# A change to a kernel

A Trainium2 kernel in Tile. Each change is traced through the code before it is run; then its result is given, and at the end why.

## The inputs

From the reference program:

~~~python
kernel_name = 'mk_xattn_seq_d4_seqx_r4_2b202d'
~~~

The reference program's inputs, by name, type and shape:

~~~text
x: float32 [4, 1024, 256]
ctx_1024: float32 [4, 77, 256]
fside_Bx16xSxS2_0: float32 [4, 16, 1024, 77]
mask_Bx16xSxS2_bk0: bool [4, 16, 1024, 77]
L0_xattn_w_qkv: float32 [256, 768]
L0_xattn_b_qkv: float32 [768]
L0_xattn_w_ckv: float32 [256, 512]
L0_xattn_b_ckv: float32 [512]
L0_xattn_g1: float32 [256]
L0_xattn_be1: float32 [256]
L0_xattn_g2: float32 [256]
L0_xattn_be2: float32 [256]
L0_xattn_gf: float32 [256]
L0_xattn_bf: float32 [256]
L0_xattn_w1: float32 [256, 1024]
L0_xattn_b1: float32 [1024]
L0_xattn_w2: float32 [1024, 256]
L0_xattn_b2: float32 [256]
L1_xattn_norm_w: float32 [256]
L1_xattn_Wq: float32 [256, 256]
L1_xattn_Wkv: float32 [256, 512]
L1_xattn_Wqf: float32 [16, 16]
L1_xattn_Wkf: float32 [16, 16]
L1_xattn_Wwin: float32 [256, 512]
L1_xattn_Wout: float32 [512, 256]
L2_xattn_Wq: float32 [256, 256]
L2_xattn_bq: float32 [256]
L2_xattn_Wk: float32 [256, 256]
L2_xattn_bk: float32 [256]
L2_xattn_Wv: float32 [256, 256]
L2_xattn_bv: float32 [256]
L2_xattn_Wo: float32 [256, 256]
L2_xattn_bo: float32 [256]
L2_xattn_gamma: float32 [256]
L2_xattn_beta: float32 [256]
L3_xattn_wq: float32 [256, 1024]
L3_xattn_wk: float32 [256, 1024]
L3_xattn_wv: float32 [256, 1024]
L3_xattn_wo: float32 [1024, 256]
L3_xattn_norm_w: float32 [256]
~~~

## The kernel

This version passes the check below. Parts that the changes do not touch are left out, as marked.

~~~python
from contextlib import ExitStack
import numpy as np
import concourse.bass as bass
import concourse.tile as tile
from concourse import mybir
from concourse.masks import make_identity
from concourse._compat import with_exitstack
F32 = mybir.dt.float32
U8 = mybir.dt.uint8
BF16 = mybir.dt.bfloat16
AF = mybir.ActivationFunctionType
ALU = mybir.AluOpType
AX = mybir.AxisListType
P = 128
NB, T, D, S = 4, 1024, 256, 77
H, DH, FF = 16, 16, 1024
NT = T // P
HP = 32
HH = H // 2
WIN = 64
HK = H * S
VW, VX = DH + 1, HP - DH - 1
NEG = -1.0e30
SC = 0.25
@with_exitstack
def tile_xattn_seq(ctx: ExitStack, tc: tile.TileContext, d: dict, out: bass.AP):
    nc = tc.nc
    cpool = ctx.enter_context(tc.tile_pool(name="const", bufs=1))
    wpool = ctx.enter_context(tc.tile_pool(name="weights", bufs=1))
    small = ctx.enter_context(tc.tile_pool(name="small", bufs=2))
    first = ExitStack()
    work = first.enter_context(tc.tile_pool(name="work", bufs=2))
    big = ctx.enter_context(tc.tile_pool(name="big", bufs=2, space=bass.MemoryType.PSUM))
    sm = ctx.enter_context(tc.tile_pool(name="sm", bufs=3, space=bass.MemoryType.PSUM))
# ... lines 35 to 54 left out
    def load_ctx(b):
        ct = small.tile([S, D], F32, name="ct", tag="sT")
        nc.sync.dma_start(out=ct, in_=d["ctx_1024"][b])
        pt = sm.tile([P, 2, S], F32, name="pt", tag="sm")
        for c in range(2):
            nc.tensor.transpose(pt[:, c, :], ct[:, c * P : (c + 1) * P], ident[:S, :S])
        nc.vector.tensor_copy(ctxT[:, b], pt)
    def load_plain(w_sb, w_dram):
        nc.sync.dma_start(out=w_sb, in_=w_dram.rearrange("(c p) n -> p c n", p=P))
    def load_padded(w_sb, w_dram):
        st = small.tile([P, 2, D], F32, name="st", tag="sT")
        load_plain(st, w_dram)
        nc.gpsimd.memset(w_sb, 0.0)
        nc.gpsimd.tensor_copy(
            w_sb.rearrange("p c (h r) -> p c h r", r=HP)[:, :, :, 0:DH],
            st.rearrange("p c (h r) -> p c h r", r=DH),
# ... lines 71 to 84 left out
    nc.gpsimd.memset(low, NEG)
# ... lines 86 to 88 left out
    nc.vector.tensor_reduce(
        onecol, ident.rearrange("p (j r) -> p j r", r=HP)[:, :, DH], axis=AX.X, op=ALU.add
# ... lines 91 to 109 left out
    qks = [work.tile([P, 2, T + S], F32, name=f"qk{i}", tag=f"qk{i}", bufs=1) for i in range(3)]
# ... lines 111 to 124 left out
    ctn = work.tile([S, NB - 1, D], F32, name="ctn", tag="hT", bufs=3)
    nc.sync.dma_start(out=ctn, in_=d["ctx_1024"][1:NB].rearrange("b s e -> s b e"))
# ... lines 127 to 129 left out
    for i, key in enumerate(("L2_Wv_t", "L2_Wk_t")):
# ... lines 131 to 139 left out
    for b in range(2, NB):
        load_x(b)
    load3("wq", work, "y", bufs=1)
    def other_contexts():
        for b in range(1, NB):
            pt = sm.tile([P, 2, S], F32, name="pt", tag="sm")
            for c in range(2):
                nc.tensor.transpose(pt[:, c, :], ctn[:, b - 1, c * P : c * P + P], ident[:S, :S])
            nc.vector.tensor_copy(ctxT[:, b], pt)
# ... lines 149 to 152 left out
        ffw[1] = wpool.tile([P, 2, FF], F32, name="w1", tag="s3")
        load_plain(ffw[1], d["L0_xattn_w1"])
    def load_w2():
        row_tile("b2", "r5", d["L0_xattn_b2"])
        ffw[2] = wpool.tile([P, 8, D], F32, name="w2", tag="s4")
        load_plain(ffw[2], d["L0_xattn_w2"])
    load_cols_of(
        ("L0_xattn_gf", 2), ("L0_xattn_bf", 2), ("L0_xattn_b1", 8), ("L1_xattn_norm_w", 2),
        ("L2_xattn_bq", 2), ("L3_xattn_norm_w", 2),
    )
# ... lines 163 to 169 stand in the diff
    mpart = [work.tile([P, 4, 4, 3], F32, name=f"mpart{i}", tag=f"mpart{i}", bufs=1) for i in range(2)]
    vas = [work.tile([P, NT, HH * VW + VX], F32, name=f"va{i}", tag=f"va{i}", bufs=1) for i in range(2)]
    vcs = [work.tile([S, H * VW + VX], F32, name=f"vc{i}", tag=f"vc{i}", bufs=1) for i in range(2)]
    def first_constants():
        clear(qks[0])
        for m in mpart:
            nc.gpsimd.memset(m, NEG)
        nc.gpsimd.tensor_copy(identb, ident)
        nc.gpsimd.memset(maskd, 0.0)
        nc.gpsimd.affine_select(
            out=maskd, in_=maskd, compare_op=ALU.is_ge, fill=NEG, base=0,
# ... lines 181 to 186 left out
    def head_masks():
        nc.gpsimd.memset(hsel, 1.0)
        nc.gpsimd.affine_select(
            out=hsel, in_=hsel, compare_op=ALU.is_ge, fill=0.0, base=0,
            pattern=[[-DH, HH]], channel_multiplier=1,
        )
        nc.gpsimd.affine_select(
            out=hsel, in_=hsel, compare_op=ALU.is_ge, fill=0.0, base=DH - 1,
            pattern=[[DH, HH]], channel_multiplier=-1,
        )
        nc.vector.tensor_reduce(
            hsel4, hsel.rearrange("p (g e) -> p e g", e=4), axis=AX.X, op=ALU.add
        )
    def later_constants():
        clear(qks[1])
        yield
        clear(qks[2])
        yield
        nc.gpsimd.memset(maskw, 0.0)
        nc.gpsimd.affine_select(
            out=maskw, in_=maskw, compare_op=ALU.is_ge, fill=NEG, base=WIN,
            pattern=[[0, 2], [-1, P + WIN]], channel_multiplier=1,
        )
        nc.gpsimd.affine_select(
# ... lines 211 to 218 stand in the diff
        v = v[..., 0:n]
        names = "p t (h r) -> p t h r" if len(v.shape) == 3 else "p (h r) -> p h r"
        return v.rearrange(names, r=VW)[..., 0:DH]
    def inv_std(rs, mv, eps, rms):
        if rms:
            nc.gpsimd.tensor_tensor(rs, mv[:, :, 0], mv[:, :, 0], ALU.mult)
            nc.gpsimd.tensor_tensor(rs, rs, mv[:, :, 1], ALU.add)
            nc.gpsimd.tensor_scalar_add(rs, rs, eps)
        else:
            nc.gpsimd.tensor_scalar_add(rs, mv[:, :, 1], eps)
        nc.gpsimd.tensor_tensor(rs, rs, nhalf, ALU.pow)
    def stats_job(res, src_of, eps, rms):
        st = small.tile([P, NT, 6], F32, name="st6", tag="st6")
        mv = small.tile([P, NT, 2], F32, name="mv", tag="mv", bufs=3)
        rs = small.tile([P, NT], F32, name="rs", tag="rs", bufs=3)
# ... lines 234 to 245 left out
    def normed(dst, src, mv, rs, t):
        if mv is None:
            nc.vector.tensor_scalar(dst, src, rs[:, t : t + 1], None, ALU.mult)
        else:
            nc.vector.tensor_scalar(
                dst, src, mv[:, t, 0:1], rs[:, t : t + 1], ALU.subtract, ALU.mult
            )
    def to_features(xT, src_of, mv, rs, g, be):
        for q in range(2):
            xn = []
            for t in range(4 * q, 4 * q + 4):
# ... lines 257 to 259 left out
                xt = small.tile([P, D], F32, name="xn", tag="xn", bufs=4)
# ... lines 261 to 264 left out
            for c in range(2):
                pt = sm.tile([P, 4, P], F32, name="ptx", tag="sm")
                for i in range(4):
                    nc.tensor.transpose(pt[:, i, :], xn[i][:, c * P : (c + 1) * P], ident)
                dst = xT[:, c, 512 * q : 512 * q + 512]
                src = pt.rearrange("p i n -> p (i n)")
                if g is None:
                    nc.vector.tensor_copy(dst, src)
                elif be is None:
                    nc.vector.tensor_scalar(dst, src, g[:, c : c + 1], None, ALU.mult)
                else:
                    nc.vector.tensor_scalar(
                        dst, src, g[:, c : c + 1], be[:, c : c + 1], ALU.mult, ALU.add
                    )
                yield None
    def project_eight(st, w, half, xT, bias, n):
        for q in range(T // n):
            pp = sm.tile([P, n], F32, name="pp", tag="sm")
            for c in range(2):
                mm(
                    pp, w[:, c, P * half : P * half + P], xT[:, c, n * q : n * q + n],
                    start=(c == 0), stop=(c == 1),
                )
            o = st[:, n * q : n * q + n]
            if bias is None:
                nc.scalar.copy(o, pp)
            else:
                nc.scalar.activation(o, pp, AF.Identity, bias=bias, scale=1.0)
            yield
    def spread(dst, st, g):
        for j in range(4):
            r = slice(64 * g + DH * j, 64 * g + DH * j + DH)
            nc.sync.dma_start(out=dst[HP * j : HP * j + DH], in_=st[r, :])
    def stage():
        return [
            work.tile([P, NT, P], F32, name="st8", tag="lw", bufs=4).rearrange("p t n -> p (t n)")
            for _ in range(2)
        ]
    def project_values(dst, xT, w, col0, brow):
        for q in range(4):
            pv = sm.tile([P, 2, P], F32, name="ppv", tag="sm")
            for i in range(2):
                t = 2 * q + i
                for c in range(2):
                    mm(
                        pv[:, i, :], xT[:, c, P * t : P * t + P], w[:, c, col0 : col0 + P],
# ... lines 311 to 313 left out
            i4 = pv.rearrange("p t (h r) -> p t h r", r=DH)
            if brow is None:
                nc.vector.tensor_copy(o, i4)
            else:
                bb = brow[:, col0 : col0 + P].rearrange("p (h r) -> p h r", r=DH)
                nc.vector.tensor_tensor(
                    o, i4, bb.unsqueeze(1).to_broadcast([P, 2, HH, DH]), ALU.add
                )
            yield
    def context_values(b, w, brow):
# ... lines 324 to 327 left out
        i3 = pv.rearrange("p (h r) -> p h r", r=DH)
        if brow is None:
            nc.vector.tensor_copy(heads_of(v), i3)
        else:
            nc.vector.tensor_tensor(
                heads_of(v), i3, brow[:S].rearrange("p (h r) -> p h r", r=DH), ALU.add
            )
        return v
    def normalise(pv, dst_of, eps):
        n = pv.shape[1]
        rec = small.tile([P, n], F32, name="rec", tag="rec", bufs=4)
# ... lines 339 to 346 left out
    class Job:
        def __init__(self, gen, n, a=0.0, b=1.0, rest=False, us=0.0):
            self.gen, self.n, self.a, self.b, self.did, self.rest = gen, n, a, b, 0, rest
            self.us = us
        def late(self, share):
            want = self.n * min(1.0, max(0.0, (share - self.a) / (self.b - self.a)))
            return want - self.did
        def piece(self):
            self.did += 1
            return next(self.gen, StopIteration) is not StopIteration
        def run(self, share):
            while self.late(share) > 1e-6:
                if not self.piece():
                    break
        def end(self):
            self.run(1.0)
            if self.rest:
                for _ in self.gen:
                    pass
# ... lines 366 to 375 left out
    def fill(share, jobs, until):
        while True:
            due = [(j.late(share) * j.us, -i) for i, j in enumerate(jobs) if j.us and j.did < j.n]
# ... lines 379 to 391 left out
    def burst(parts):
        rows = [it.matmuls(p, ps) for it, p, ps in parts]
# ... lines 394 to 398 left out
        for it, p, ps in parts:
            it.take(p, ps)
    def pair_tile():
        return big.tile([P, 2, 512], F32, name="ps", tag="big")
    def step(items, jobs):
# ... lines 404 to 415 left out
        work = sum(j.n * j.us for j in jobs)
        if work:
            reads = [0.3 + n * (0.1 + c / 455.0) - f / 600.0 for *_, n, c, f in bursts]
            lo, hi = -3.0, 30.0
            for _ in range(40):
                more = (lo + hi) / 2
                if sum(max(0.0, r + more) for r in reads) > work:
# ... lines 423 to 428 left out
        total, at, left = sum(needs), 0.0, 0.0
# ... lines 430 to 445 left out
    def maxima_into(qT, q0, m):
# ... lines 447 to 450 left out
        nc.vector.tensor_tensor(qs, pm.rearrange("p i n -> p (i n)"), qs, ALU.add)
    def extra_of(m):
        return m.rearrange("p i (j r) -> p i j r", r=HP)[:, :, :, DH]
    def settle(pv, dst_of, eps, then=None):
        sT = small.tile([P, 512], F32, name="sT", tag="sT")
        nc.scalar.copy(sT, pv)
        def rest():
            pt = sm.tile([P, 4, 4, HP], F32, name="pt4", tag="sm")
            for i in range(4):
                nc.tensor.transpose(
                    pt[:, i].rearrange("p j r -> p (j r)"), sT[:, P * i : P * i + P], ident
                )
            rec = small.tile([P, 4, 4], F32, name="rec4", tag="rec4")
            if eps is None:
                nc.vector.reciprocal(rec, pt[:, :, :, DH])
            else:
                nc.vector.tensor_scalar(rec, pt[:, :, :, DH], eps, None, ALU.add)
                nc.vector.reciprocal(rec, rec)
            nc.vector.tensor_tensor(
                dst_of, pt[:, :, :, 0:DH], rec.unsqueeze(3).to_broadcast([P, 4, 4, DH]), ALU.mult
            )
            if then:
                then()
        defer(1, rest)
    sums_in = {}
    class Max0:
        def __init__(self, u, segs, last):
            self.u, self.segs, self.last, self.own = u, segs, last, None
            if isinstance(segs, int):
                self.own = segs
                self.segs = [
                    (t, 0, S + P * t, S + P * t + P) for t in range(4 * segs, 4 * segs + 4)
                ]
            self.cols = sum(k1 - k0 for _, _, k0, k1 in self.segs)
        def matmuls(self, p, ps):
            u = self.u
            heads = tuple(enumerate((2 * p, 2 * p + 1)))
            rounds, o = [], 0
            for t, _, k0, k1 in self.segs:
                qs = slice(P * t, P * t + P)
                rounds.append([
                    ((ps[:, i, o : o + k1 - k0], u["qT"][rows_of(j), qs],
                      u["kT"][rows_of(j), k0:k1]), dict(start=(o == 0), stop=True))
# ... lines 494 to 496 left out
            if self.own is not None:
                rounds.append([
                    ((ps[:, i], identb, maskd.rearrange("p k n -> p (k n)")),
                     dict(start=False, stop=True))
                    for i in range(2)
                ])
            return rounds
        def take(self, p, ps):
            o = 0
            if self.own is not None:
                nc.vector.tensor_reduce(
                    mpart[self.own][:, :, 2 * p : 2 * p + 2, 0].rearrange("p t j -> p j t"),
                    ps.rearrange("p j (t n) -> p j t n", n=P), axis=AX.X, op=ALU.max,
                )
            for t, ci, k0, k1 in self.segs if self.own is None else ():
                bl, i = divmod(t, 4)
                w = k1 - k0
                nc.vector.tensor_reduce(
                    mpart[bl][:, i, 2 * p : 2 * p + 2, ci], ps[:, :, o : o + w],
                    axis=AX.X, op=ALU.max,
                )
                o += w
            if self.last is not None and p:
                u, bl = self.u, self.last
                m = mrow[bl]
                nc.vector.tensor_reduce(
                    extra_of(m), mpart[bl], axis=AX.X, op=ALU.max, negate=True
                )
                def into():
                    maxima_into(u["qT"], 512 * bl, m)
                    u["maxed"].add(bl)
# ... lines 528 to 533 left out
    def maxima0(u):
        return [Max0(u, segs, {4: 0, 10: 1}.get(i)) for i, segs in enumerate(MAX0)]
    class Sum0:
        def __init__(self, u, bl, kts, last):
            self.u, self.bl, self.kts, self.last = u, bl, kts, last
# ... lines 539 to 547 left out
        def matmuls(self, p, ps):
            u, n, rounds = self.u, self.n, []
            assert self.bl in u["maxed"]
            for kt, a, q, w in self.places():
                k0 = 0 if kt < 0 else S + P * kt
                q += 512 * self.bl
                rounds.append([
                    ((ps[:n, i, a : a + w], u["kT"][rows_of(j), k0 : k0 + n],
                      u["qT"][rows_of(j), q : q + w]), {})
                    for i, j in enumerate((2 * p, 2 * p + 1))
                ])
            return rounds
        def take(self, p, ps):
            if self.pe is None:
                self.pe = work.tile([P, 4, 512], F32, name="pe", tag="pe")
            o, n, k = self.lo, self.n, len(self.kts)
            pp = self.pe[:, 2 * p : 2 * p + 2]
            nc.scalar.activation(pp[:n, :, o:512], ps[:n, :, o:512], AF.Exp, scale=SC)
# ... lines 566 to 571 left out
        def sums(self):
            u, bl, n = self.u, self.bl, self.n
            quad = u["quad"]
            if self.kts[0] < 0:
                sums_in[0] = pvp.tile([P, 512], F32, name="pv0", tag="pv")
            pv = sums_in[0]
            for kt, a, q, w in self.places():
                for j in range(4):
                    if kt < 0:
                        lv = u["vc"][:, VW * (4 * quad + j) :]
                    else:
                        lv = u["va"][:, kt, VW * (4 * (quad % 2) + j) :]
                    mm(
                        pv[rows_of(j), q : q + w], lv[:, 0:HP], self.pe[:n, j, a : a + w],
# ... lines 586 to 592 stand in the diff
                    nc.gpsimd.tensor_tensor(xh, xh, ao.rearrange("p t j r -> p t (j r)"), ALU.add)
                settle(pv, ao, None, add)
    def weights0(u):
        return [
            Sum0(u, bl, kts, kts == (4 * bl + 2,)) for bl in range(2)
            for kts in ((-1,), *((kt,) for kt in range(4 * bl + 1)), (4 * bl + 1, 4 * bl + 3), (4 * bl + 2,))
        ]
    shared = {}
    made = []
    def new_unit(b, quad):
        qk = qks[len(made) % 3]
        made.append(quad)
        nc.sync.dma_start(
            out=qk[DH::HP, 0, 0:T].rearrange("p (i n) -> p i n", n=P),
            in_=zrow.unsqueeze(1).to_broadcast([4, NT, P]),
        )
        return dict(b=b, quad=quad, qT=qk[:, 0, :], kT=qk[:, 1, :], maxed=set())
    def heads0(b, half, dst):
        def begin(quad):
            u = dst[0, b, quad] = new_unit(b, quad)
            u["va"], u["vc"] = vas[half], vcs[b % 2]
            spread(u["kT"][:, 0:S], shared["kc", b][:, half, :], quad % 2)
            return u["qT"], u["kT"][:, S:]
        sts = stage()
        to = begin(2 * half)
        xT = shared["xT0", b]
        for k in range(2):
            yield from project_eight(
                sts[k], wqk0[:, k], half, xT, bqk0[:, 2 * k + half : 2 * k + half + 1], D
            )
            spread(to[k][:, 0:T], sts[k], 0)
        to = begin(2 * half + 1)
        for k in range(2):
            spread(to[k][:, 0:T], sts[k], 1)
        yield
    def stats0(b):
        res = shared["st0", b] = []
        yield from stats_job(res, lambda t: xs[b][:, t, :], 1e-5, False)
    def features0(b):
        xT = shared["xT0", b] = work.tile([P, 2, T], F32, name="xT0", tag="xT")
        mv, rs = shared["st0", b]
        yield from to_features(
            xT, lambda t: xs[b][:, t, :], mv, rs, cols["L0_xattn_g1"], cols["L0_xattn_be1"]
        )
    def values0(b, half):
        yield from project_values(vas[half], shared["xT0", b], wv0, P * half, rows["bv0"])
    def context0(b):
# ... lines 640 to 646 left out
        kc = shared["kc", b] = work.tile([P, 2, S], F32, name="kc", tag="kc", bufs=1)
        nc.vector.tensor_tensor(
            kc, pk, bck0.unsqueeze(2).to_broadcast([P, 2, S]), ALU.add
# ... lines 650 to 653 left out
    def ffn_norms(b):
        x = xs[b]
        y = shared["y", b] = work.tile([P, NT, D], F32, name="y", tag="y", bufs=1)
        res = []
        yield from stats_job(res, lambda t: x[:, t, :], 1e-5, False)
        mv, rs = res
        for t in range(NT):
            normed(y[:, t, :], x[:, t, :], mv, rs, t)
            nc.gpsimd.tensor_tensor(y[:, t, :], y[:, t, :], rows["g2"], ALU.mult)
            nc.gpsimd.tensor_tensor(y[:, t, :], y[:, t, :], rows["be2"], ALU.add)
            yield
        res = shared["sty", b] = []
        yield from stats_job(res, lambda t: y[:, t, :], 1e-5, False)
    def ffn_features(b):
        y = shared["y", b]
        yT = shared["yT", b] = work.tile([P, 2, T], F32, name="yT", tag="xT")
        mv, rs = shared["sty", b]
        yield from to_features(
            yT, lambda t: y[:, t, :], mv, rs, cols["L0_xattn_gf"], cols["L0_xattn_bf"]
        )
    def ffn(b):
        x, yT = xs[b], shared["yT", b]
        hs = {}
        for q in range(5):
            for half in range(2):
                if q < 4:
                    h = hs[q, half] = work.tile([P, 4, D], F32, name="hT", tag="hT", bufs=3)
                    for f in range(4):
                        ph = sm.tile([P, D], F32, name="ph", tag="sm")
                        fs = slice(P * (4 * half + f), P * (4 * half + f + 1))
                        for c in range(2):
                            mm(
                                ph, ffw[1][:, c, fs], yT[:, c, D * q : D * q + D],
                                start=(c == 0), stop=(c == 1),
                            )
                        nc.vector.tensor_scalar(
                            h[:, f, :], ph,
                            cols["L0_xattn_b1"][:, 4 * half + f : 4 * half + f + 1], None, ALU.add,
                        )
                        if half and f == 3:
                            for k in range(2):
                                nc.scalar.activation(hs[q, k], hs[q, k], AF.Gelu)
                        yield
                if q and half == 0:
                    h2 = [hs.pop((q - 1, k)) for k in range(2)]
                    for i in range(2):
                        xq = x[:, 2 * q - 2 + i, :]
                        n = D if whole else P
                        for a in range(0, D, n):
                            po = sm.tile([P, n], F32, name="po", tag="sm")
                            for f in range(8):
                                mm(
                                    po, h2[f // 4][:, f % 4, P * i : P * i + P],
                                    ffw[2][:, f, a : a + n], start=(f == 0), stop=(f == 7),
                                )
                            nc.vector.tensor_tensor(xq[:, a : a + n], po, xq[:, a : a + n], ALU.add)
                            if a + n == D:
                                nc.gpsimd.tensor_tensor(xq, xq, rows["b2"], ALU.add)
                            for _ in range(n // 64):
                                yield
    NS = NB * S
# ... lines 715 to 718 left out
    HALF, DIAG = HH * S * P, S * P + DH
# ... lines 720 to 740 left out
    def values2():
# ... lines 742 to 748 left out
        for b in range(NB):
# ... lines 750 to 754 left out
            for e in range(2):
                to = kept_v[b, e].rearrange("(j x) -> j x", x=DIAG)[:, 0 : S * P]
                nc.sync.dma_start(
                    out=to.rearrange("j (s p) -> s j p", p=P)[:, :, 0:DH],
                    in_=v[:, P * e : P * e + P].rearrange("s (j r) -> s j r", r=DH),
                )
            yield
    def keys2():
        for o in range(2):
            pk = of_contexts(l2["Wk"], o)
            for e in range(4):
                k = place(3, NS)
                nc.vector.tensor_scalar(
                    k, pk, cols["L2_xattn_bk"][:, o : o + 1], hsel4[:, e : e + 1],
                    ALU.add, ALU.mult,
# ... lines 770 to 792 left out
    def heads3(key):
        kv = shared[key] = [
            work.tile([P, 3, NS], F32, name="kv3", tag="hT", bufs=3) for _ in range(3)
# ... lines 796 to 799 left out
    def keys3():
        for f in range(8):
            for c in range(2):
                pg = [sm.tile([P, NS], F32, name="pg", tag="sm") for _ in range(2)]
                for e in range(2):
                    r = slice(64 * e, 64 * e + 64)
                    mm(
                        pg[e], l3["wq"][r, f, P * c : P * c + P], shared["wk"][f // 3][r, f % 3, :],
# ... lines 808 to 814 left out
    def folded3():
        two = [slice(0, 64), slice(64, P)]
        yield from folded(
# ... lines 818 to 825 left out
    l1 = {}
    def load_wout():
        l1["wout"] = wpool.tile([P, 4, D], F32, name="wout", tag="s7")
        load_plain(l1["wout"], d["L1_xattn_Wout"])
    def feature_weights():
        wf = small.tile([DH, 2, 4, HP], F32, name="wf", tag="sT")
        nc.gpsimd.memset(wf, 0.0)
        for i, key in enumerate(("L1_Wkf_t", "L1_Wqf_t")):
            for j in range(4):
                nc.sync.dma_start(out=wf[:, i, j, 0:DH], in_=d[key])
# ... lines 836 to 840 left out
        l1["wf"] = cpool.tile([P, P], F32, name="wfd")
        nc.gpsimd.memset(l1["wf"], 0.0)
        for j in range(4):
            nc.vector.tensor_copy(l1["wf"][rows_of(j), rows_of(j)], pf[rows_of(j), rows_of(j)])
        yield
    def load1():
        w = plain_pair("w1q")
        l1["wq"], l1["wwk"] = w[:, 0], w[:, 1]
        w = wpool.tile([P, 2048], F32, name="w1v", tag="s2")
        l1["wk"] = w[:, 0:1024].rearrange("p (c n) -> p c n", c=2)
        l1["wv"] = w[:, 1024:1536].rearrange("p (c n) -> p c n", c=2)
        l1["wwv"] = w[:, 1536:2048].rearrange("p (c n) -> p c n", c=2)
        load_padded(l1["wk"], d["L1_xattn_Wkv"][:, 0:256])
        load_plain(l1["wq"], d["L1_xattn_Wq"])
        load_plain(l1["wwk"], d["L1_xattn_Wwin"][:, 0:256])
        load_plain(l1["wv"], d["L1_xattn_Wkv"][:, 256:512])
        load_plain(l1["wwv"], d["L1_xattn_Wwin"][:, 256:512])
    class Max1:
        cols = 384
        def __init__(self, u, w):
            self.u, self.w = u, w
        def matmuls(self, p, ps):
            u, w = self.u, self.w
            rounds = []
            for i in range(2):
                t = 2 * w + i
                cuts = ((P * t - WIN, P * t + P, 0),) if t else ((0, WIN, 0), (0, P, WIN))
                for k0, k1, o in cuts:
                    rounds.append([
                        ((ps[:, e, 256 * i + o : 256 * i + o + k1 - k0],
                          u["qT"][rows_of(j), P * t : P * t + P], u["kT"][rows_of(j), k0:k1]),
# ... lines 872 to 892 stand in the diff
                    u["maxed"].add(bl)
                defer(1, into)
    def head_cols(u, key, bl):
        quad = u["quad"]
        return shared[key, u["b"], quad // 2][:, 4 * bl : 4 * bl + 4, 64 * (quad % 2) :][
            :, :, 0:64
        ].rearrange("p t (j r) -> p t j r", r=DH)
    class Lin1:
        cols = 512
        def __init__(self, u, bl):
            self.u, self.bl, self.pe = u, bl, None
        def matmuls(self, p, ps):
            u = self.u
            q = slice(512 * self.bl, 512 * self.bl + 512)
            return [[
                ((ps[:S, i, :], shared["kf", u["b"]][rows_of(j), u["quad"], :], u["qT"][rows_of(j), q]), {})
                for i, j in enumerate((2 * p, 2 * p + 1))
            ]]
        def take(self, p, ps):
            if self.pe is None:
                self.pe = work.tile([P, 4, 512], F32, name="pel", tag="pe")
            nc.scalar.activation(
                self.pe[:S, 2 * p : 2 * p + 2, :], ps[:S], AF.Square, bias=1.0, scale=0.5
# ... lines 916 to 925 left out
    class Win1:
# ... lines 927 to 929 left out
        def matmuls(self, p, ps):
            u, rounds = self.u, []
            assert {self.w // 2, min(1, (self.w + 1) // 2)} <= u["maxed"]
            for i in range(2):
                k0 = P * (2 * self.w + i)
                rounds.append([
                    ((ps[:, e, 256 * i : 256 * i + P + WIN], u["kT"][rows_of(j), k0 : k0 + P],
                      u["qT"][rows_of(j), k0 : k0 + P + WIN]), {})
                    for e, j in enumerate((2 * p, 2 * p + 1))
                ])
            return rounds
        def take(self, p, ps):
            if self.pe is None:
                self.pe = work.tile([P, 4, 2, 256], F32, name="pew", tag="pe")
            pp = self.pe[:, 2 * p : 2 * p + 2]
            nc.scalar.activation(
                pp[:, :, :, 0 : P + WIN],
                ps.rearrange("p j (i n) -> p j i n", i=2)[:, :, :, 0 : P + WIN], AF.Exp, scale=SC,
# ... lines 948 to 953 left out
            nc.gpsimd.affine_select(
                out=pf[:, :, WIN : P + WIN], in_=pf[:, :, WIN : P + WIN],
# ... lines 956 to 958 left out
        def sums(self):
# ... lines 960 to 964 left out
            def add(kt, o, cut, first):
# ... lines 966 to 972 left out
            for i in range(2):
                o = P * ((2 * w + i) % 4)
                add(2 * w + i, o, slice(0, min(P + WIN, 512 - o)), o == 0)
            if w == 1:
                keep = u["edge"] = work.tile([P, 4, WIN], F32, name="edge", tag="edge")
                nc.gpsimd.tensor_copy(keep, self.pe[:, :, 1, P : P + WIN])
            if w == 2:
                for j in range(4):
                    mm(
                        pv[rows_of(j), 0:WIN],
# ... lines 983 to 987 left out
    def weights1(u):
        if (u["b"], u["quad"]) == (NB - 1, 2):
            w = wpool.tile([P, 2048], F32, name="lw3", tag="s1")
            w = w.rearrange("p (k t n) -> p k t n", k=2, n=P)
            shared["lin", NB - 1, 1], shared["win", NB - 1, 1] = w[:, 0], w[:, 1]
        elif u["quad"] % 2 == 0:
            for key in ("lin", "win"):
                shared[key, u["b"], u["quad"] // 2] = work.tile(
                    [P, NT, P], F32, name=key, tag="lw", bufs=4
                )
        return [Lin1(u, 0), Win1(u, 0), Win1(u, 1), Lin1(u, 1), Win1(u, 2), Win1(u, 3)]
    def heads1(b, half, dst):
        def begin(quad):
            u = dst[1, b, quad] = new_unit(b, quad)
            u["va"], u["vc"] = vas[half], vcs[b % 2]
            return u["qT"], u["kT"]
        if b == 0:
            sts = shared["st8", 0, half]
        else:
# ... lines 1007 to 1017 stand in the diff
        yield
    def stats1(b):
        res = shared["st1", b] = []
        yield from stats_job(res, lambda t: xs[b][:, t, :], 1e-6, True)
    def features1(b):
        xT = shared["xT1", b] = work.tile([P, 2, T], F32, name="xT1", tag="xT")
        rs = shared["st1", b][1]
        yield from to_features(
            xT, lambda t: xs[b][:, t, :], None, rs, cols["L1_xattn_norm_w"], None
        )
    def values1(b, half):
        yield from project_values(vas[half], shared["xT1", b], l1["wwv"], P * half, None)
    def context1(b):
        pk = sm.tile([P, 4, S], F32, name="pk1", tag="sm")
        for g in range(4):
            for c in range(2):
                mm(
                    pk[:, g, :], l1["wk"][:, c, P * g : P * g + P], ctxT[:, b, c, :],
                    start=(c == 0), stop=(c == 1),
                )
        kx = work.tile([P, 4, S], F32, name="kx", tag="kx", bufs=1)
        nc.vector.tensor_copy(kx, pk)
        yield
        context_values(b, l1["wv"], None)
        yield
        pk = sm.tile([P, 4, S], F32, name="pkf", tag="sm")
        mm(pk.rearrange("p g s -> p (g s)"), l1["wf"], kx.rearrange("p g s -> p (g s)"))
        kf = work.tile([P, 4, S], F32, name="kf", tag="kf")
        nc.vector.tensor_copy(kf, pk)
        shared["kf", b] = kf
        yield
    def combine1(b, half):
        x = xs[b]
        lin, win = shared["lin", b, half], shared["win", b, half]
        for q in range(4):
            pt = sm.tile([P, 4, P], F32, name="ptc", tag="sm")
            for i in range(2):
                for k, src in enumerate((lin, win)):
                    nc.tensor.transpose(pt[:, 2 * i + k, :], src[:, 2 * q + i, :], ident)
            ct = small.tile([P, 4, P], F32, name="cT", tag="sT")
            nc.scalar.copy(ct, pt)
            yield
            yield
            po = sm.tile([P, 2, D], F32, name="po1", tag="sm")
            for i in range(2):
                for k in range(2):
                    mm(
                        po[:, i, :], ct[:, 2 * i + k, :], l1["wout"][:, 2 * k + half, :],
                        start=(k == 0), stop=(k == 1),
                    )
            xq = x[:, 2 * q : 2 * q + 2, :]
            nc.vector.tensor_tensor(xq, po, xq, ALU.add)
            yield
# ... lines 1071 to 1074 left out
    def turned(s, group, pT):
        n = min(4, NC - 4 * group)
        ps = sm.tile([P, 4, P], F32, name="psT", tag="sm")
        for k in range(n):
            c = 4 * group + k
            nc.tensor.transpose(ps[:, k, :], s[:, P * c : P * c + P], ident)
        nc.scalar.copy(pT[:, 4 * group : 4 * group + n, :], ps[:, 0:n, :])
    def new_scores():
        s = late.tile([P, P * NC], F32, name="s", tag="s", bufs=4)
        nc.gpsimd.memset(s[:, HK:], 0.0)
        return s
    def load2():
        w = wpool.tile([P, 2, 2, D], F32, name="w2q", tag="s3")
        for i, key in enumerate(("L2_Wq_t", "L2_Wo_t")):
# ... lines 1089 to 1121 left out
    def prep2(b):
        x = xs[b]
        xT = late.tile([P, 2, T], F32, name="xT2", tag="xT")
        yield from to_features(xT, lambda i: x[:, i, :], None, None, None, None)
        qT = late.tile([P, 2, T], F32, name="qT2", tag="gs")
# ... lines 1127 to 1148 left out
    def slot2(i, tiles, at, gap2):
# ... lines 1150 to 1163 left out
        if a:
            for o in range(2):
                ps = pair_tile()
# ... lines 1167 to 1237 left out
    def features3(b):
        xT = shared["xT3", b] = late.tile([P, 2, T], F32, name="xT3", tag="xT")
# ... lines 1240 to 1251 left out
    def slot3(i, tiles, at, gap2):
        a, p2 = None, tiles.get(i - 2)
        if i < NB * NT:
            b, t = divmod(i, NT)
            a = tiles[i] = dict(b=b, t=t)
            G, _ = shared["b3", b]
            xT = shared["xT3", b]
            s = a["s"] = new_scores()
            m = small.tile([P, H], F32, name="m3", tag="m16")
        if p2:
            pT = late.tile([P, NC, P], F32, name="pT", tag="pT", bufs=3)
        for o in range(2):
            if p2:
                turned(p2["s"], o, pT)
            if a:
                ps = pair_tile()
                for e in range(2):
                    k0 = (2 * o + e) * 4 * S
                    for c in range(2):
                        mm(
                            ps[:, e, 0 : 4 * S], xT[:, c, P * t : P * t + P],
                            G[:, c, k0 : k0 + 4 * S], start=(c == 0), stop=(c == 1),
                        )
                pv = ps[:, :, 0 : 4 * S].rearrange("p i (h s) -> p i h s", s=S)
                mo = m[:, HH * o : HH * o + HH].rearrange("p (i h) -> p i h", i=2)
                nc.vector.tensor_reduce(mo, pv, axis=AX.X, op=ALU.max)
                nc.vector.tensor_tensor(
                    s[:, HH * S * o : HH * S * (o + 1)].rearrange("p (i h s) -> p i h s", i=2, s=S),
                    pv, mo.unsqueeze(3).to_broadcast([P, 2, 4, S]), ALU.subtract,
# ... lines 1281 to 1284 left out
        if a:
            nc.scalar.activation(s[:, 0:HK], s[:, 0:HK], AF.Exp)
            s3 = s[:, 0:HK].rearrange("p (h k) -> p h k", k=S)
            den = small.tile([P, H], F32, name="den", tag="den")
            nc.vector.tensor_reduce(den, s3, axis=AX.X, op=ALU.add)
            nc.vector.reciprocal(den, den)
            nc.gpsimd.tensor_tensor(
                s3, s3, den.unsqueeze(2).to_broadcast([P, H, S]), ALU.mult
            )
        if p2:
# ... lines 1295 to 1300 left out
            nc.vector.tensor_tensor(xt, po, xt, ALU.add)
# ... lines 1302 to 1308 left out
    units = {}
    live = {}
    def keep(key, gen):
        if key not in live:
            live[key] = gen()
        return live[key]
    def jobs0(b, quad):
        j = []
        if quad % 2 == 0:
            a = 0.4 if (b, quad) == (0, 0) else 0.0
            j.append(Job(keep(("h0", b, quad // 2), None), 1, a, a + 0.01, True))
        if (b, quad) in ((0, 0), (0, 2), (1, 0)):
            more_places()
        if b == 0 and quad == 0:
            j.append(Job(later_constants(), 3, 0.0, 0.4))
            j.append(Job(keep("c00", None), 1, 0.1, 0.2, us=0.85))
# ... lines 1325 to 1335 left out
        if (b, quad) in ((1, 0), (1, 1)):
            j.append(Job(keep("f3", folded3), 15 - 6 * quad, 0.0, 1.0, quad == 1, us=0.85))
        if quad == 0 and b + 1 < NB:
            j.append(Job(stats0(b + 1), 8, 0.3 if b == 0 else 0.0, 1.0))
        if quad == 1:
            j.append(Job(values0(b, 1), 4, 0.15, 0.95, us=0.85))
            j.append(Job(keep(("h0", b, 1), lambda: heads0(b, 1, units)), 8, 0.0, 0.85, us=0.85))
            if b:
                j.append(Job(ffn_norms(b - 1), 24, 0.2, 1.0))
        if quad == 2:
            if b:
                j.append(Job(ffn_features(b - 1), 8, 0.0, 0.35))
            if b + 1 < NB:
                j.append(Job(features0(b + 1), 8, 0.62, 1.0))
            else:
                j.append(Job(stats1(0), 8, 0.0, 0.5))
                j.append(Job(features1(0), 8, 0.62, 1.0))
        if quad == 3:
            if b + 1 < NB:
                j.append(Job(values0(b + 1, 0), 4, 0.15, 0.9, us=0.85))
                j.append(Job(context0(b + 1), 2, 0.0, 0.4, us=0.9))
                j.append(Job(keep(("h0", b + 1, 0), lambda: heads0(b + 1, 0, units)), 8, 0.15, 0.85, us=0.85))
            else:
                j.append(Job(context1(0), 3, 0.3, 0.5))
                j.append(Job(values1(0, 0), 4, 0.4, 0.95, us=0.85))
                j.append(Job(keep(("h1", 0, 0), lambda: heads1(0, 0, units)), 4, 0.45, 0.85, us=1.7))
        for fb, n, a, last in (
            (b - 1, 15, 0.4, 0) if quad == 2 else (b - 1, 11, 0.0, 0) if quad == 3 else
            (b - 2, 24, 0.0, 0) if quad == 0 else (b - 2, 14, 0.0, 1),
        ):
            if fb >= 0:
                j.append(Job(keep(("ffn", fb), lambda: ffn(fb)), n, a, 0.97, last, us=0.85))
        return j
# ... lines 1369 to 1401 stand in the diff
        for t in ts:
            out.append((ms.pop(0) if ms and not isinstance(t, Lin1) else None, t))
        return out + [(m, None) for m in ms]
    run(stats0(0))
    first_constants()
    head_masks()
    next(keep("c00", lambda: context0(0)))
    run(features0(0))
    run4 = keep(("h0", 0, 0), lambda: heads0(0, 0, units))
    for _ in range(8):
        next(run4)
    prev = []
    for b in range(NB):
        for quad in range(4):
# ... lines 1416 to 1427 left out
            u = units[0, b, quad]
            step(pair_up(maxima0(u), prev), jobs0(b, quad))
            prev = weights0(u)
    shared["st8", 0, 1] = stage()
    whole.append(True)
    for b in range(NB):
        for quad in range(4):
            u = units[1, b, quad]
            step(pair_up([Max1(u, w) for w in range(4)], prev), jobs1(b, quad))
            prev = weights1(u)
            if (b, quad) == (1, 1):
# ... lines 1439 to 1445 stand in the diff
    late = ctx.enter_context(tc.tile_pool(name="late", bufs=2))
    kb = shared["k2"] = late.tile([P, 2, 4, NB, S], F32, name="kb", tag="kb", bufs=1)
    nc.sync.dma_start(out=kb.rearrange("p o h b s -> p o h (b s)"), in_=kept_k)
    load_sides(0)
    run(loads2(0))
    run(prep2(0))
    def slots(slot, lag, jobs_of, ending=None):
        tiles = {}
        for i0 in range(0, NB * NT, NT):
            jobs = jobs_of(i0 // NT)
# ... lines 1456 to 1464 left out
        def rest():
            for i in range(NB * NT, NB * NT + lag):
# ... lines 1467 to 1469 left out
    def jobs2(b):
        j = []
        if b == 0:
            j.append(Job(combine1(NB - 1, 1), 12, 0.0, 0.45, True))
        if b + 1 < NB:
            j.append(Job(loads2(b + 1), 1, 0.4, 0.41))
            j.append(Job(prep2(b + 1), 12, 0.1, 0.95, True))
        if 0 < b < NB:
            j.append(Job(norm2(b - 1), 16, 0.45, 1.0))
        if b == NB - 1:
# ... lines 1480 to 1483 left out
    def jobs3(b):
        j = []
        if b == 0:
            j.append(Job(norm2(NB - 1), 16, 0.15, 1.0))
        if b + 1 < NB:
# ... lines 1489 to 1493 left out
def kernel(**inputs):
    import concourse.bacc as bacc
    from concourse.bass_utils import run_bass_kernel_spmd
# ... lines 1497 to 1499 left out
    a["fside_t"] = fside.transpose(0, 2, 1, 3).reshape(NB, T, HK)
    a["mask_t"] = mask.transpose(0, 2, 1, 3).reshape(NB, T, HK)
    for k in ("Wkf", "Wqf"):
        a[f"L1_{k}_t"] = a.pop(f"L1_xattn_{k}").T
    for k in ("Wq", "Wk", "Wv", "Wo"):
        a[f"L2_{k}_t"] = a.pop(f"L2_xattn_{k}").T
    a["L3_wq"] = a.pop("L3_xattn_wq").T
# ... lines 1507 to 1514 left out
    out = nc.dram_tensor("out", (NB, T, D), F32, kind="ExternalOutput").ap()
# ... lines 1516 to 1519 left out
~~~

## The check

Each version is built for the chip and then run in the instruction-level simulator with its race detector on. The run must end, and the outputs must be finite and agree with the reference within bounds. A version can fail by a data race, a semaphore race, a deadlock, NaN or inf, wrong values, a read of memory that it has not written, or a refusal by the build. The simulator fills memory that was never written with NaN and refuses most reads of bytes that still belong to an earlier tile. Tile gives a tile its slot at its first write; tiles of one tag take their slots in the order in which the code first writes them, while other ready work may be reordered; a deadlock over slots is found when the kernel is built. The race detector takes semaphore waits and drains, with what follows from them, as order. Queue order serves between TensorE's matmuls and transposes, except in the row-tile case below; on another engine it does not order a compute instruction's write after an earlier compute instruction's read, whatever the distance. It also counts as data races, when nothing orders them, two engines on one PSUM bank and 32-partition quadrant, reads included; two matmuls from different row tiles of one tiling mode into one bank and quadrant; and two Pool instructions in which different Q7 cores both read or both write the same 16 partitions, the cores being counted from each operand's start partition. A wait on an engine's compute instruction covers its earlier compute instructions. Most reads of SBUF or PSUM bytes last written under another tensor's name are refused, padding included.

## Change 1, to the kernel above

~~~diff
--- before.py
+++ after.py
@@ -163,7 +163,6 @@
     identb = cpool.tile([P, P], BF16, name="identb")
     maskd = work.tile([P, 4, P], BF16, name="maskd", tag="maskd", bufs=1)
     maskw = work.tile([P, 2, P + WIN], BF16, name="maskw", tag="maskw", bufs=1)
-    maskw2 = work.tile([P, 2, P + WIN], BF16, name="maskw2", tag="maskw2", bufs=1)
     hsel = work.tile([P, HH], F32, name="hsel", tag="hsel", bufs=1)
     hsel4 = work.tile([P, 4], F32, name="hsel4", tag="hsel4", bufs=1)
     mrow = [work.tile([P, 4, P], F32, name=f"mrow{i}", tag=f"mrow{i}", bufs=1) for i in range(2)]
@@ -211,8 +210,7 @@
             out=maskw, in_=maskw, compare_op=ALU.is_ge, fill=NEG, base=0,
             pattern=[[0, 2], [1, P + WIN]], channel_multiplier=-1,
         )
-        nc.gpsimd.tensor_copy(maskw2, maskw)
-        nc.gpsimd.memset(maskw2[:, 0, 0:WIN], NEG)
+        nc.gpsimd.memset(maskw[:, 0, 0:WIN], NEG)
         yield
     def heads_of(v):
         n = v.shape[-1] // VW * VW
@@ -586,7 +584,8 @@
                         start=(kt < 0), stop=self.last, skip_group_check=True,
                     )
             if self.last:
-                ao = small.tile([P, 4, 4, DH], F32, name="ao", tag="ao")
+                ao = small.tile([P, 768], F32, name="ao", tag="ao", bufs=1)
+                ao = ao[:, 0 : 16 * DH].rearrange("p (t j r) -> p t j r", t=4, r=DH)
                 x = xs[u["b"]]
                 xh = x[:, 4 * bl : 4 * bl + 4, 64 * quad : 64 * quad + 64]
                 def add():
@@ -872,21 +871,20 @@
                          dict(start=not rounds, stop=True))
                         for e, j in enumerate((2 * p, 2 * p + 1))
                     ])
-            rounds.append([
-                ((ps[:, e].rearrange("p (i n) -> p i n", i=2)[:, :, 0 : P + WIN], identb,
-                  maskw if w else maskw2), dict(start=False, stop=True))
-                for e in range(2)
-            ])
             return rounds
         def take(self, p, ps):
             u, w = self.u, self.w
             bl, o = divmod(2 * w, 4)
             m = mrow[bl]
             mo = extra_of(m)[:, o : o + 2, 2 * p : 2 * p + 2].rearrange("p i j -> p j i")
-            nc.vector.tensor_reduce(
-                mo, ps.rearrange("p j (i n) -> p j i n", i=2)[:, :, :, 0 : P + WIN],
-                axis=AX.X, op=ALU.max, negate=True,
+            n = P + WIN
+            v = small.tile([P, 4 * n], F32, name="ms", tag="ao", bufs=1)
+            v = v.rearrange("p (j i n) -> p j i n", j=2, n=n)
+            nc.vector.tensor_tensor(
+                v, ps.rearrange("p j (i n) -> p j i n", i=2)[:, :, :, 0:n],
+                (maskw[:, 1:2] if w else maskw).unsqueeze(1).to_broadcast([P, 2, 2, n]), ALU.add,
             )
+            nc.vector.tensor_reduce(mo, v, axis=AX.X, op=ALU.max, negate=True)
             if w % 2 and p:
                 def into():
                     maxima_into(u["qT"], 512 * bl, m)
@@ -1007,11 +1005,12 @@
             y = work.tile([P, NT, D], F32, name="st8", tag="y", bufs=1)
             y = y.rearrange("p t n -> p (t n)")
             sts = [y[:, T * k : T * k + T] for k in range(2)]
+        xT = shared["xT1", b]
+        yield from project_eight(sts[0], l1["wq"], half, xT, None, 512)
         to = begin(2 * half)
-        xT = shared["xT1", b]
-        for k, w in enumerate((l1["wq"], l1["wwk"])):
-            yield from project_eight(sts[k], w, half, xT, None, 512)
-            spread(to[k][:, 0:T], sts[k], 0)
+        spread(to[0][:, 0:T], sts[0], 0)
+        yield from project_eight(sts[1], l1["wwk"], half, xT, None, 512)
+        spread(to[1][:, 0:T], sts[1], 0)
         to = begin(2 * half + 1)
         for k in range(2):
             spread(to[k][:, 0:T], sts[k], 1)
@@ -1369,33 +1368,38 @@
     def jobs1(b, quad):
         j = []
         h = 4 * b + quad
-        if h == 0:
-            j.append(Job(keep(("ffn", 2), None), 24, 0.0, 1.0))
+        if h <= 1:
+            j.append(Job(keep(("ffn", 2), None), (22, 16)[h], 0.0, 1.0, h == 1))
         if h == 1:
-            j.append(Job(keep(("ffn", 2), None), 14, 0.0, 1.0, True))
             j.append(Job(ffn_norms(3), 24, 0.2, 1.0))
         if h == 2:
-            j.append(Job(ffn_features(3), 8, 0.0, 0.5))
+            j.append(Job(ffn_features(3), 8, 0.0, 0.3))
         if 2 <= h <= 5:
-            j.append(Job(keep(("ffn", 3), lambda: ffn(3)), (14, 11, 25, 14)[h - 2],
-                         0.6 if h == 2 else 0.0, 1.0, h == 5))
+            j.append(Job(keep(("ffn", 3), lambda: ffn(3)), (17, 12, 17, 18)[h - 2],
+                         0.35 if h == 2 else 0.0, 1.0, h == 5))
         if quad % 2 == 0:
             j.append(Job(keep(("h1", b, quad // 2), None), 1, 0.0, 0.01, True))
+        if quad < 2:
+            j.append(Job(keep(("h1", b, 1), lambda: heads1(b, 1, units)), 2,
+                         0.0 if quad else 0.2, 0.75 if quad else 0.95))
         if quad == 1:
-            j.append(Job(keep(("h1", b, 1), lambda: heads1(b, 1, units)), 4, 0.0, 0.75))
-            j.append(Job(values1(b, 1), 4, 0.25, 0.95))
-        if quad == 2 and b + 1 < NB:
-            j.append(Job(stats1(b + 1), 8, 0.0, 0.6))
-            j.append(Job(features1(b + 1), 8, 0.65, 1.0))
-        if quad == 3 and b + 1 < NB:
-            j.append(Job(context1(b + 1), 3, 0.0, 0.3))
-            j.append(Job(values1(b + 1, 0), 4, 0.25, 0.9))
-            j.append(Job(keep(("h1", b + 1, 0), lambda: heads1(b + 1, 0, units)), 4, 0.1, 0.75))
-        cb, half, a, last = (
-            (b - 1, 0, 0.0, 1), (b - 1, 1, 0.4, 0), (b - 1, 1, 0.0, 1), (b, 0, 0.4, 0)
+            j.append(Job(values1(b, 1), 4, 0.15, 0.95))
+        if b + 1 < NB:
+            if quad == 1:
+                j.append(Job(stats1(b + 1), 8, 0.0, 0.8))
+            if quad == 2:
+                j.append(Job(features1(b + 1), 8, 0.0, 0.5))
+            if quad == 3:
+                j.append(Job(context1(b + 1), 3, 0.0, 0.3))
+                j.append(Job(values1(b + 1, 0), 4, 0.2, 0.95))
+            if quad > 1:
+                j.append(Job(keep(("h1", b + 1, 0), lambda: heads1(b + 1, 0, units)), 2,
+                             0.0 if quad == 3 else 0.55, 0.75 if quad == 3 else 1.0))
+        cb, half, n, a, last = (
+            (b - 1, 0, 8, 0.0, 1), (b - 1, 1, 4, 0.4, 0), (b - 1, 1, 8, 0.0, 1), (b, 0, 4, 0.4, 0)
         )[quad]
         if cb >= 0:
-            j.append(Job(keep(("comb", cb, half), lambda: combine1(cb, half)), 6, a, 1.0, last))
+            j.append(Job(keep(("comb", cb, half), lambda: combine1(cb, half)), n, a, 1.0, last))
         return j
     def pair_up(ms, ts):
         out, ms = [], list(ms)
@@ -1439,7 +1443,7 @@
                 load2()
     step(
         pair_up([], prev),
-        [Job(keep(("comb", 3, 0), None), 6, 0.0, 1.0, True)],
+        [Job(keep(("comb", 3, 0), None), 8, 0.0, 1.0, True)],
     )
     flush()
     first.close()
~~~

### Trace

**Step 1. Hunks in order.**
- `maskw2` is dropped (work pool, 2·192·2 = 768 bytes per partition).
- `later_constants` puts NEG into `maskw[:, 0, 0:WIN]`.
- `ao` becomes `[P, 768]` F32, tag `ao`, `bufs=1`, viewed as [P,4,4,16].
- `Max1.matmuls` loses its mask round; `Max1.take` adds `maskw` on VectorE into `ms` (same tag `ao`), then reduces it.
- `heads1` projects `sts[0]` before `begin(2 * half)`.
- `jobs1` is rescheduled; `features1`, `stats1`, `heads1`, `ffn` and `combine1` move. Tags touched: xn, xT, y, lw, hT, mv, rs, st6, sT, sm.
- The final `comb` job takes 8 pieces.

**Step 2. Mask contents.** For w = 0, t = 0 needs slot 0 with 64 leading columns at NEG, and t = 1 the plain band. Both slots of `maskw` come from selects whose slot step is 0, so slot 1 stays plain. For w > 0 the code takes `maskw[:, 1:2]`. Values agree with the removed `maskw if w else maskw2`.

**Step 3. PSUM columns read.** Without the mask round, is every column read still written? For t = 0 the cuts write 0..64 and 64..192; for t = 1, cut (64, 256, 0) writes 256..448. The read takes `[..., 0:n]`, n = 192, from 0 and 256. The first round has `start=not rounds` true for both e, each in its own bank; later rounds overwrite clear bits. `ps[:, e]` belongs to one row tile j within an item. Closed.

**Step 4. New operands.** `v` is 768 = 2·2·192. The add has one PSUM input and one SBUF bf16 input, three free dims. The Trainium skill's PSUM page allows VectorE at most one tensor input from PSUM, and that holds. Output is F32 in SBUF. The operand is legal.

**Step 5. Tag `ao` with one slot.** At the phase boundary `sums` calls `ao`'s `tile()` and its writes wait in `rest`, while `Max1.take` may write `ms` first. The slot goes at the first write; `ms` is written and reduced inside one `take`, and `ao` is written in `rest` and read by `then()` at once. No two uses nest. The tag gains 1024 bytes if it had two 1024-byte slots, with 768 lost in work; the total cannot be formed from the printed lines.

**Step 6. `heads1` order and tag y.** Pieces 1 and 2 fill `sts[0]`; piece 3 calls `begin`. For half 1 that falls in quad 1, for the next half 0 in quad 3, so the `qks` rotation stays in the same quads. At h = 2 `heads1(1, 0)` writes tag y from share 0.55, while `ffn_features(3)` reads its y until 0.3. That order holds.

**Step 7. Counts.** `ffn` yields 32 + 32 = 64; ffn(2): 15 + 11 + 22 + 16 = 64; ffn(3): 17 + 12 + 17 + 18 = 64. `combine1` shows 3 yields for each of 4 q, 12 = 4 + 8. Four pieces leave one `cT` (tag sT) alive into the next quad, until its second piece, near share 1/8; earlier code with six pieces over a step kept it for about a third of one. No fault seen there.

**Step 8. mv, rs, st6.** At h = 1 `ffn_norms(3)` and `stats1(1)` overlap: three mv/rs pairs, against `bufs=3`. The st6 tag has two default slots; the second `ffn_norms` statistics begin after the first ended. It fits.

**Step 9. xT.** At h = 2 `yT`(3) and `xT1`(1) take two slots. ffn(2) ended at h = 1 (rest), and `heads1(0, 1)` and `values1(0, 1)` had their project pieces by then. The next, `xT1`(2), comes at h = 6, after ffn(3) ended at h = 5. Closed.

**Step 10. Tag xn at h = 2.** Which transposing jobs overlap? `Job(ffn_features(3), 8, 0.0, 0.3)` and `Job(features1(b + 1), 8, 0.0, 0.5)`, both in (b, quad) = (0, 2). Before, they ran 0.0–0.5 and 0.65–1.0. Both are `to_features`, with `xt = small.tile(... tag="xn", bufs=4)`: each q needs four xn tiles alive until its c = 1 transposes, and `yield None` stands between c = 0 and c = 1. Two generators can therefore want eight from four.

**Step 11. Interleaving by hand.** Call the pieces F and G. Lines 261 to 264 are left out; eight pieces with four printed yields suggest two more yields per q, one after each two xn tiles, but this is not shown. Also unseen is the share step. F wants 8s/0.3, G wants 8s/0.5; F is earlier in the list.

With that eight-piece form and a share step of 1/12:
- s = 0.083: F 3, G 2. First writes: f0..f3, then g0..g3.
- s = 0.167: F 5, G 3. F4 frees f0..f3; F5 asks for f4, f5, behind g0..g3.
- s = 0.25: F 7, G 4. F6 and F7 precede G4.

F7's `ptx` (tag sm) needs f4..f7. These need g0..g3 freed, hence G4's transposes. G4's own `ptx` is a later sm tile, first written after F7's in code order. So F7 waits on G4 and G4 on F7: a cycle.

With a step under 0.0375: F1 (f0, f1), G1 (g0, g1) fill all four slots; F2's f2, f3 wait for f0 or g0 to be freed, each of which needs its generator's remaining xn tiles. Again a cycle. A step of 0.05 escapes: G4 falls at 0.2 and F7 at 0.25.

**Step 12. The four-yield form.** If there are no further yields, F1 writes f0..f3 and c = 0; each even piece frees them. With 1/12, F runs 3 and G 2 first: f4..f7 are held for F4, and G1's `ptx` waits on them while standing before F4's `ptx` in tag sm. The same cycle follows. Reordering of other ready work does not open it, because both tags keep their first-write order.

**Step 13. Weighing.** Mask, operands, y, xT and statistics close. The xn overlap at h = 2 breaks most interleavings tried, and the escape depends on unseen share steps. If it escapes, the riskiest new access is the VectorE add of `ps` and `maskw`, closed by the cuts in step 3. Forecast: a slot deadlock found at the build.

Verdict before the run: it deadlocks (chance of passing: 30 in 100).

### Result

The version deadlocked.

~~~text
DeadlockException: Deadlock detected!
Tile xn_9334 (needed by I-9335, InstTensorScalarPtr from kernel.py::246) is waiting for a slot of tag 'xn' (without tag= or offset=, a tile's tag is its name) of pool 'small' (bufs=4); all of that tag's slots are held by xn_9306, xn_9308, xn_9310, xn_9312.
If the tiles on a line above must be live at the same time, raise bufs= for their tag or give some of them another tag.
  line 1520, in kernel: with tile.TileContext(nc) as tc:
~~~

## Trying a fix

Steps 10 to 12 found this: at h = 2 `ffn_features(3)` and `features1(1)` interleave over tag `xn`, `bufs=4`. Line 246 of the failing file is `normed`'s branch for `mv is None`, so xn_9334 belongs to `features1`; xn_9306 to xn_9312 fill the tag. The windows must be disjoint.

~~~diff
--- before.py
+++ after.py
@@ -1389,5 +1389,5 @@
                 j.append(Job(stats1(b + 1), 8, 0.0, 0.8))
             if quad == 2:
-                j.append(Job(features1(b + 1), 8, 0.0, 0.5))
+                j.append(Job(features1(b + 1), 8, 0.3 if h == 2 else 0.0, 0.5))
             if quad == 3:
                 j.append(Job(context1(b + 1), 3, 0.0, 0.3))
~~~

At h = 2 `features1(1)` now starts at 0.3, where the eight pieces of `ffn_features(3)` end; the latter is also earlier in the job list, likely served first at each share. All `xT1` pieces still end at 0.5, before `heads1(1, 0)` at 0.55. Other quads keep their windows. What remains is a hidden second fault: the unseen space total with the larger `ao`, or the mask add. These look closed, so passing is likely. Chance of passing: 80 in 100.

The patched version passed the check.

The pass confirms that keeping `features1` clear of `ffn_features` at h = 2 removes the deadlock, and that the larger `ao` and the mask add pass the check; it was not run on a chip. It does not show which interleaving locked. The serving order at each share was a guess at left-out lines. The patch cures the fault and gives up only the overlap that the change gave these two jobs in that step.

## Why change 1 failed

The deciding rule, from the settled account of Tile, is that tiles of one tag are first written in code order, so a later tile cannot pass an earlier one that still waits for its first write, whether it lacks a slot or its data. Before the change the two `to_features` jobs of that step had separate windows, 0.0–0.5 and 0.65–1.0, so one had released its `xn` tiles before the other began.

On a chip. The build stops while the instructions are being ordered, so no program exists and nothing reaches a chip.

The trace in hindsight. Step 10 decided it, and it holds: two `to_features` jobs in one step on four `xn` slots. The passing run of the patched version, which changes nothing but that window, bears it out. The recount agrees with step 11: at 1/12, 2.22 and 1.33 give pieces 3 and 2; at 0.25, 6.67 and 4 give 7 and 4.

Steps 11 and 12 rest on left-out yields and an unseen share step. In both cycles of step 11 the waiter would be an `ffn_features` tile, whereas the message names a `features1` tile. Step 12's order, with f4..f7 holding the slots and G1 waiting, fits better.

The result settles that the actual interleaving does not escape; which one occurred stays open. No second fault appeared.

To carry over. When a job schedule is moved, list the generators that now overlap and add up the slots each holds across its `yield`; if the sum exceeds `bufs`, follow the first-write order of every tag they share, here `xn`, `sm` and `xT`.
